# A change to a kernel

A Trainium2 kernel in raw Bass. Each change is traced through the code before it is run; then its result is given, and at the end why.

## The inputs

From the reference program:

~~~python
kernel_name = 'mk_adj_preln_d1_adj_r2_a96294'
_drawn_inputs = setup_inputs
def setup_inputs(seed: int=0):
    np.random.seed(seed)
    _w = jnp.asarray
    def _rec_inputs():
        import jax
        import jax.numpy as jnp
        _gk = jax.random.key(seed)
        x = -0.0005207 + 1.001 * jax.random.normal(jax.random.fold_in(_gk, 1), (4096, 128), jnp.float32)
        _a = jax.random.bernoulli(jax.random.fold_in(_gk, 2), 0.00195312, (4096, 4096))
        adj = _a.astype(jnp.int32)
        return (x, adj)
    x, adj = _rec_inputs()
    def _L0_gnn_setup():
        import jax, jax.numpy as jnp
        import numpy as np
        MIN_NORM = 1e-15
        EPS = 1e-07
        MASK_FILL = -9000000000000000.0
        def logmap0(x, c):
            K = 1.0 / c
            sqrtK = K ** 0.5
            y = x[:, 1:]
            y_norm = jnp.clip(jnp.linalg.norm(y, axis=-1, keepdims=True), MIN_NORM)
            theta = jnp.clip(x[:, :1] / sqrtK, 1.0 + EPS)
            res = sqrtK * jnp.arccosh(theta) * y / y_norm
            return jnp.concatenate([jnp.zeros_like(x[:, :1]), res], axis=1)
        def proj(x, c):
            K = 1.0 / c
            y = x[:, 1:]
            x0 = jnp.sqrt(K + jnp.sum(y * y, axis=-1, keepdims=True))
            return jnp.concatenate([x0, y], axis=1)
        def expmap0(u, c):
            K = 1.0 / c
            sqrtK = K ** 0.5
            x = u[:, 1:]
            x_norm = jnp.clip(jnp.linalg.norm(x, axis=-1, keepdims=True), MIN_NORM)
            theta = x_norm / sqrtK
            res = jnp.concatenate([sqrtK * jnp.cosh(theta), sqrtK * jnp.sinh(theta) * x / x_norm], axis=1)
            return proj(res, c)
        key = jax.random.key(seed)
        k1, k2, k3, k4, k5 = jax.random.split(key, 5)
        N, D_in, D_out = (4096, 128, 128)
        x = jax.random.normal(k1, (N, D_in), dtype=jnp.float32)
        adj = jax.random.randint(k2, (N, N), 0, 2, dtype=jnp.int32)
        W_gcn = jax.random.normal(k3, (D_in - 1, D_out - 1), dtype=jnp.float32)
        std_w = 1.414 * (2.0 / (D_out + D_out)) ** 0.5
        W_att = jax.random.normal(k4, (D_out, D_out), dtype=jnp.float32) * std_w
        std_a = 1.414 * (2.0 / (2 * D_out + 1)) ** 0.5
        a_att = jax.random.normal(k5, (2 * D_out, 1), dtype=jnp.float32) * std_a
        return {'x': x, 'adj': adj, 'k': 1, 'W_gcn': W_gcn, 'W_att': W_att, 'a_att': a_att}
    _L0_gnn_all = _L0_gnn_setup()
    _L0_gnn_in = {k: v for k, v in _L0_gnn_all.items() if k in ('W_gcn', 'W_att', 'a_att')}
    del _L0_gnn_all
    return {'x': x, 'adj': adj, 'L0_gnn_W_gcn': _L0_gnn_in['W_gcn'], 'L0_gnn_W_att': _L0_gnn_in['W_att'], 'L0_gnn_a_att': _L0_gnn_in['a_att']}
def setup_inputs(seed=0):
    import zlib
    import numpy as np
    out = dict(_drawn_inputs(seed))
    spreads = {}
    factors = {}
    for name, (base, spread) in spreads.items():
        noise = np.random.default_rng([zlib.crc32(name.encode()), seed]).standard_normal(out[name].shape)
        drawn = base * np.exp(spread * noise) if base else spread * noise
        out[name] = jnp.asarray(drawn.astype(out[name].dtype))
    for name, factor in factors.items():
        out[name] = (out[name] * factor).astype(out[name].dtype)
    return out
~~~

## The kernel

This version passes the check below. Parts that the changes do not touch are left out, as marked.

~~~python
import math
from contextlib import ExitStack
import concourse.bass as bass
from concourse import mybir
N, D = 4096, 128
P = 128
NB = N // P
HALF = 512
TILE = 2048
HT = TILE // 2
WIDE_B, SLIM_B = 8, 4
WIDE_N, SLIM_N = 3, 2
CHUNKS = WIDE_N + SLIM_N
WT = NB // 2
ST = NB // 4
TILES = WIDE_N * WT + SLIM_N * ST
SLOTS = WT
MASKS = 4
UNITS = 2 * WIDE_N + SLIM_N
QB = HALF // P
QN = NB // QB
XG = 4
GB = NB // XG
LN_EPS = 1e-5
EPS = 2.0 ** -23
S_EPS = math.sqrt(EPS * (EPS + 2.0))
NORM2_MIN = 1e-30
ROOT_SCALE = 2.0 ** 40
HALF_ROOT = 2.0 ** -21
MASK_FILL = -9000000000000000.0
SHIFT = 60.0
RANGE_LIMIT = 125.0
SPLIT_SCALE = 512.0
V = {n: i + 1 for i, n in enumerate(
    ["rden", "em0", "y0", "em1", "y1", "lift", "one_q", "re", "quot", "root", "xp", "rxp", "u", "m",
     "w", "ryn", "f", "ns", "re2", "quot2", "root2", "rn", "ren",
     "diff", "F", "hsum", "col0", "o0", "o1"])}
A = {n: i + 1 for i, n in enumerate(
    ["acc", "e0", "e1", "q", "ln1", "exp1", "ln_w", "sig", "ssq", "ln2", "exp2", "exp_n"])}
NV, NA = len(V), len(A)
STAGES = 8
WIDE_STAGES = {5: [0], 6: [1], 8: [2], 9: [3], 10: [4], 13: [5], 14: [6], 15: [7]}
SLIM_STAGES = [
    {1: [0], 2: [1], 3: [2], 4: [3, 4], 6: [5], 7: [6, 7]},
    {1: [0], 2: [1], 3: [2], 4: [3, 4], 6: [5], 7: [6, 7]}]
def build(nc, x, adj_t, w_gcn, w_gcn_t, w_att, w_att_t, a2, out):
    f32, bf16, f16, i32 = mybir.dt.float32, mybir.dt.bfloat16, mybir.dt.float16, mybir.dt.int32
    ALU, ACT, AX = mybir.AluOpType, mybir.ActivationFunctionType, mybir.AxisListType
    x_blocks = x.rearrange("(p b) d -> p b d", b=NB)
    out_blocks = out.rearrange("(p b) d -> p b d", b=NB)
    halves = adj_t.rearrange("t p (h n) -> t h p n", h=2)
    with ExitStack() as ctx:
        def sb(name, shape, dt):
            return ctx.enter_context(nc.sbuf_tensor(name, shape, dt))
        def sem(name):
            return ctx.enter_context(nc.semaphore(name))
        raw = sb("raw", [P, SLOTS, TILE], i32)
        xs = sb("xs", [P, NB, D], f32)
        H = sb("H", [P, NB, D], f32)
# ... lines 60 to 66 left out
        def prep(width):
            used[0] += width
            return arena[:, used[0] - width:used[0]]
        def raw_f32(first, slots):
            return raw[:, first:first + slots, :].rearrange("p s n -> p (s n)").bitcast(f32)
        z = raw_f32(SLOTS - 6, 2).rearrange("p (b d) -> p b d", d=D)
        sqz = raw_f32(SLOTS - 4, 2).rearrange("p (b d) -> p b d", d=D)
# ... lines 74 to 76 left out
        E = sb("E", [P, WIDE_B, D], f32)
        y = sb("y", [P, WIDE_B, D], f32)
        sq, sig = E, y
        mean_rest = y[0:1, 0:3, :]
        empty = E[0:1, :, :].rearrange("o b d -> o (b d)").bitcast(bf16)
# ... lines 82 to 93 left out
        col = {n: prep(NB) for n in
               ["msum", "mean", "d", "m2", "ve", "lv", "r0", "rstd", "u1", "zq", "acosh1", "r",
                "wq", "n2", "dd", "ln_n", "e_n", "re_n", "root_n", "en", "ren", "sh2", "ch", "rch",
                "u", "w", "acosh2", "rn", "rw"]}
        col |= {n: sb("c_" + n, [P, NB], f32) for n in ["gr", "t", "p", "f"]}
        pair = prep(2 * NB).rearrange("p (a b) -> p a b", a=2)
# ... lines 100 to 107 left out
        small = {n: sb("s_" + n, [P, WIDE_B], f32) for n in
                 ["rden", "q", "xp", "rxp", "u", "m", "w", "acosh", "ryn", "f", "ssq", "ns",
                  "ln2", "e2", "re2", "quot2", "root2", "rn", "en", "ren", "diff", "F", "hsum"]}
        sp = sb("sp", [P, 2, WIDE_B], f32)
        sp_e = sb("sp_e", [P, 2, WIDE_B], f32)
# ... lines 113 to 117 left out
        mixG = raw_f32(3, 1)
        pG = mixG[:, 0:HALF].rearrange("p (b j) -> p b j", b=SLIM_B)
        pTG = mixG[:, HALF:2 * HALF]
        accG = mixG[:, 2 * HALF:3 * HALF]
        hG = mixG[:, 3 * HALF:3 * HALF + D]
        sG = raw_f32(8, 8).rearrange("p (b j) -> p b j", b=SLIM_B)
        tG = sb("tG", [P, 2], f32)
        nmG = sb("nmG", [P, SLIM_B], f32)
        def psum(name, shape):
            return ctx.enter_context(nc.psum_tensor(name, shape, f32))
        acc_wide = psum("acc_wide", [P, 2, HALF])
        Z = psum("Z", [P, 2, QB, D])
# ... lines 130 to 137 left out
        raw_in = [sem(f"raw_in{s}") for s in range(SLOTS)]
        stored = sem("stored")
        x_again = sem("x_again")
        att_t_in = sem("att_t_in")
# ... lines 142 to 180 left out
        mrow_done = sem("mrow_done")
        tail_dve = sem("tail_dve")
        tail_act = sem("tail_act")
        tail_mm = sem("tail_mm")
        tail_flag = sem("tail_flag")
# ... lines 186 to 197 left out
        block = ctx.enter_context(nc.Block())
        @block.sync
        def _(eng):
            def load_x(g):
                G = slice(g * GB, (g + 1) * GB)
                eng.dma_start(xs[:, G, :], x_blocks[:, G, :]).then_inc(x_in[g], 16)
            load_x(0)
            load_x(1)
            eng.dma_start(waT[:, :], w_att_t).then_inc(att_t_in, 16)
            eng.dma_start(a2s[:, :], a2).then_inc(att_t_in, 16)
            load_x(2)
            eng.wait_ge(zero_done, 3)
            eng.dma_start(wgT[1:P, 1:P], w_gcn_t).then_inc(gcn_in, 16)
            eng.dma_start(wg[1:P, 1:P], w_gcn).then_inc(gcn_in, 16)
            load_x(3)
            eng.dma_start(wa[1:P, 1:P], w_att[1:P, 1:P]).then_inc(att_in, 16)
            def load(tile, s):
                eng.dma_start(raw[:, s, :], adj_t[tile]).then_inc(raw_in[s], 16)
            def store(chunk, first, blocks):
                eng.wait_ge(tail_dve, NV * (chunk + 1))
                B = slice(first, first + blocks)
                eng.dma_start(out_blocks[:, B, :], xs[:, B, :]).then_inc(stored, 16)
            for s in range(SLOTS - 6):
                load(s, s)
            eng.wait_ge(tp_done, QN)
            eng.wait_ge(roots_ready, 1)
            for s in range(SLOTS - 6, SLOTS - 2):
                load(s, s)
            eng.wait_ge(sqH_done, QN + 1)
            for s in range(SLOTS - 2, SLOTS):
                load(s, s)
            with eng.Fori(1, WIDE_N) as c:
                for k in range(WT):
                    eng.wait_ge(masked, c * WT - WT + k + 1)
                    load(c * WT + k, k)
            for s in range(SLOTS):
                tile = WIDE_N * WT + s
                eng.wait_ge(masked, tile - SLOTS + 1)
                load(tile, s)
                if s == 0:
                    store(0, 0, WIDE_B)
            for c in range(1, WIDE_N):
                store(c, c * WIDE_B, WIDE_B)
            for c in range(SLIM_N):
                store(WIDE_N + c, WIDE_N * WIDE_B + c * SLIM_B, SLIM_B)
            eng.wait_ge(stored, 16 * CHUNKS)
            eng.wait_ge(wide_done, 1)
            go = eng.value_load(wide[0:1, 0:1], min_val=0, max_val=1)
            with eng.If(go == 1):
                eng.dma_start(xs[:, :, :], x_blocks).then_inc(x_again, 16)
                def unit(u, first, sides):
                    n = len(sides)
                    with eng.Fori(0, WT // n) as k:
                        for i, side in enumerate(sides):
                            eng.wait_ge(g_free, u * WT + k * n + (i + 1))
                            eng.dma_start(rawG, halves[first + k, side]).then_inc(g_raw, 16)
                    eng.wait_ge(tail_dve, u * NV + NV * (CHUNKS + 1))
                    eng.dma_start(out_blocks[:, bass.ds(u * SLIM_B, SLIM_B), :],
                                  xs[:, bass.ds(u * SLIM_B, SLIM_B), :]).then_inc(stored, 16)
                with eng.Fori(0, WIDE_N) as c:
                    for h in range(2):
                        unit(c * 2 + h, c * WT, [h])
                with eng.Fori(0, SLIM_N) as c:
                    unit(c + 2 * WIDE_N, c * ST + WIDE_N * WT, [0, 1])
                eng.wait_ge(stored, 16 * (CHUNKS + UNITS))
        def Z_block(n, b):
            return Z[:, b // (n // 2), b % (n // 2), :]
        def tail_vector(eng, stages, n, block0, c, extra=0):
            s = {k: v[:, 0:n] for k, v in small.items()}
            vb, ab = c * NV + extra * NV, c * NA + extra * NA
            halves_of = [range(h * n // 2, (h + 1) * n // 2) for h in range(2)]
            def own(name):
                eng.wait_ge(tail_dve, vb + V[name])
            def step(ins):
                ins.then_inc(tail_dve, 1)
            if 0 in stages:
                eng.wait_ge(tail_mm, c + extra + 1)
                step(eng.reciprocal(s["rden"].rearrange("p (h b) -> p h b", h=2), Z[:, :, 0:n // 2, 0]))
            if 1 in stages:
                for h, blocks in enumerate(halves_of):
                    eng.wait_ge(tail_act, ab + A[f"e{h}"])
                    B = slice(blocks[0], blocks[-1] + 1)
                    step(eng.tensor_scalar(out=E[:, B, :], in0=E[:, B, :], scalar1=1.0, scalar2=-1.0,
                                           op0=ALU.min, op1=ALU.add))
                    own(f"em{h}")
                    for b in blocks:
                        ins = eng.scalar_tensor_tensor(out=y[:, b, :], in0=Z_block(n, b), scalar=s["rden"][:, b:b + 1],
                                                       in1=E[:, b, :], op0=ALU.mult, op1=ALU.max)
                    step(ins)
            if 2 in stages:
                eng.wait_ge(tail_act, ab + A["q"])
                step(eng.tensor_scalar(out=sp[:, 0, 0:n], in0=s["q"], scalar1=NORM2_MIN, scalar2=ROOT_SCALE,
                                       op0=ALU.max, op1=ALU.mult))
                step(eng.tensor_scalar(out=sp[:, 1, 0:n], in0=s["q"], scalar1=1.0, scalar2=None, op0=ALU.add))
            if 3 in stages:
                eng.wait_ge(tail_act, ab + A["exp1"])
                step(eng.reciprocal(sp_r[:, :, 0:n], sp_e[:, :, 0:n]))
                own("re")
                step(eng.tensor_tensor(sp_r[:, :, 0:n], sp[:, :, 0:n], sp_r[:, :, 0:n], op=ALU.mult))
                own("quot")
                step(eng.tensor_tensor(sp_s[:, :, 0:n], sp_e[:, :, 0:n], sp_r[:, :, 0:n], op=ALU.add))
                own("root")
                step(eng.tensor_scalar(out=s["xp"], in0=sp_s[:, 1, 0:n], scalar1=0.5, scalar2=1.0,
                                       op0=ALU.mult, op1=ALU.add))
                own("xp")
                step(eng.reciprocal(s["rxp"], s["xp"]))
                own("rxp")
                step(eng.tensor_tensor(s["u"], s["q"], s["rxp"], op=ALU.mult))
                step(eng.tensor_scalar(out=s["m"], in0=sp_s[:, 0, 0:n], scalar1=HALF_ROOT, scalar2=S_EPS,
                                       op0=ALU.mult, op1=ALU.max))
                own("m")
                step(eng.scalar_tensor_tensor(out=s["w"], in0=s["u"], scalar=EPS, in1=s["m"],
                                              op0=ALU.max, op1=ALU.add))
                step(eng.reciprocal(s["ryn"], sp_s[:, 0, 0:n]))
            if 4 in stages:
                eng.wait_ge(tail_act, ab + A["ln_w"])
                own("ryn")
                step(eng.scalar_tensor_tensor(out=s["f"], in0=s["acosh"], scalar=1.0 / HALF_ROOT,
                                              in1=s["ryn"], op0=ALU.mult, op1=ALU.mult))
            if 5 in stages:
                eng.wait_ge(tail_act, ab + A["ssq"])
                step(eng.tensor_scalar(out=s["ns"], in0=s["ssq"], scalar1=NORM2_MIN, scalar2=ROOT_SCALE,
                                       op0=ALU.max, op1=ALU.mult))
            if 6 in stages:
                eng.wait_ge(tail_act, ab + A["exp2"])
                step(eng.reciprocal(s["re2"], s["e2"]))
                own("re2")
                step(eng.tensor_tensor(s["quot2"], s["ns"], s["re2"], op=ALU.mult))
                own("quot2")
                step(eng.tensor_tensor(s["root2"], s["e2"], s["quot2"], op=ALU.add))
                own("root2")
                step(eng.reciprocal(s["rn"], s["root2"]))
            if 7 in stages:
                eng.wait_ge(tail_act, ab + A["exp_n"])
                step(eng.reciprocal(s["ren"], s["en"]))
                own("ren")
                step(eng.tensor_tensor(s["diff"], s["en"], s["ren"], op=ALU.subtract))
                own("diff")
                step(eng.scalar_tensor_tensor(out=s["F"], in0=s["diff"], scalar=0.5 / HALF_ROOT, in1=s["rn"],
                                              op0=ALU.mult, op1=ALU.mult))
                step(eng.tensor_tensor(s["hsum"], s["en"], s["ren"], op=ALU.add))
                own("hsum")
                rows = xs[:, bass.ds(block0, n), :]
                if extra:
                    eng.wait_ge(x_again, 16)
                step(eng.scalar_tensor_tensor(out=rows[:, :, 0], in0=s["hsum"], scalar=0.5, in1=rows[:, :, 0],
                                              op0=ALU.mult, op1=ALU.add))
                for blocks in halves_of:
                    for b in blocks:
                        ins = eng.scalar_tensor_tensor(out=rows[:, b, 1:D], in0=sig[:, b, 1:D],
                                                       scalar=s["F"][:, b:b + 1], in1=rows[:, b, 1:D],
                                                       op0=ALU.mult, op1=ALU.add)
                    step(ins)
        def tail_scalar(eng, n, acc_src, acc_sem, acc_val, c, extra=0):
            s = {k: v[:, 0:n] for k, v in small.items()}
            vb, ab = c * NV + extra * NV, c * NA + extra * NA
            halves_of = [range(h * n // 2, (h + 1) * n // 2) for h in range(2)]
            def step(ins):
                ins.then_inc(tail_act, 1)
            if extra or not isinstance(c, int) or c > 0:
                eng.wait_ge(tail_mm, c + extra)
            eng.wait_ge(acc_sem, acc_val)
            step(eng.activation(accS[:, 0:n * P], acc_src, ACT.Copy))
            eng.wait_ge(tail_dve, vb + V["rden"])
            for blocks in halves_of:
                for b in blocks:
                    ins = eng.activation(E[:, b, :], Z_block(n, b), ACT.Exp, scale=s["rden"][:, b:b + 1])
                step(ins)
            for h, blocks in enumerate(halves_of):
                eng.wait_ge(tail_dve, vb + V[f"y{h}"])
                for b in blocks:
                    ins = eng.activation(sq[:, b, 1:D], y[:, b, 1:D], ACT.Square, accum_out=s["q"][:, b:b + 1])
            step(ins)
            eng.wait_ge(tail_dve, vb + V["one_q"])
            step(eng.activation(sp_e[:, :, 0:n], sp[:, :, 0:n], ACT.Ln))
            eng.wait_ge(tail_act, ab + A["ln1"])
            step(eng.activation(sp_e[:, :, 0:n], sp_e[:, :, 0:n], ACT.Exp, scale=0.5))
            eng.wait_ge(tail_dve, vb + V["w"])
            step(eng.activation(s["acosh"], s["w"], ACT.Ln, bias=1.0))
            eng.wait_ge(tail_dve, vb + V["f"])
            for b in range(n):
                ins = eng.activation(sig[:, b, :], y[:, b, :], ACT.Sigmoid, scale=s["f"][:, b:b + 1])
            step(ins)
            eng.wait_ge(tail_act, ab + A["sig"])
            for b in range(n):
                ins = eng.activation(sq[:, b, 1:D], sig[:, b, 1:D], ACT.Square, accum_out=s["ssq"][:, b:b + 1])
            step(ins)
            eng.preload_act_table_set("natural_log_exp_and_others")
            eng.wait_ge(tail_dve, vb + V["ns"])
            step(eng.activation(s["ln2"], s["ns"], ACT.Ln))
            eng.wait_ge(tail_act, ab + A["ln2"])
            step(eng.activation(s["e2"], s["ln2"], ACT.Exp, scale=0.5))
            eng.wait_ge(tail_dve, vb + V["root2"])
            step(eng.activation(s["en"], s["root2"], ACT.Exp, scale=HALF_ROOT))
        def tail_flags(eng, n, c, extra=0):
            eng.wait_ge(tail_act, c * NA + (extra * NA + A["acc"]))
            eng.tensor_scalar(out=empty[:, 0:n * P], in0=accS[0:1, 0:n * P], scalar1=0.0,
                              scalar2=None, op0=ALU.is_equal).then_inc(tail_flag, 1)
        def tail_tensor(eng, n, c, extra=0):
            eng.wait_ge(tail_act, c * NA + (extra * NA + A["acc"]))
            for b in range(n):
                nc.tensor.matmul(Z_block(n, b), accS[:, b * P:(b + 1) * P], wa[:, :],
                                 start=(b % (n // 2) == 0), stop=False)
            eng.wait_ge(tail_flag, c + extra + 1)
            for b in range(n):
                for i in range(3):
                    last = nc.tensor.matmul(Z_block(n, b), empty[:, b * P:(b + 1) * P], mean_parts[:, i, :],
                                            start=False, stop=(b % (n // 2) == n // 2 - 1 and i == 2))
            last.then_inc(tail_mm, 1)
        @block.gpsimd
        def _(eng):
# ... lines 409 to 414 left out
                              base=0, pattern=[[-1, P]], channel_multiplier=1).then_inc(ident_done, 1)
            eng.memset(ones_row[:, :], 1.0).then_inc(const_done, 1)
            eng.memset(inv_n[:, :], 1.0 / N).then_inc(const_done, 1)
            eng.wait_ge(zero_done, 3)
            eng.memset(wa[0:1, 0:1], 1.0).then_inc(const_done, 1)
            for u in range(QN):
                B = slice(u * QB, (u + 1) * QB)
                eng.wait_ge(z_done, u + 1)
                eng.tensor_tensor(sqz[:, B, :], z[:, B, :], z[:, B, :], op=ALU.mult).then_inc(sqz_done, 1)
            eng.wait_ge(mrow_copied, 1)
            for i in range(3):
                if i > 0:
                    eng.tensor_tensor(mean_rest[:, i, :], mean_rest[:, i - 1, :], mean_parts[:, i - 1, :],
                                      op=ALU.subtract).then_inc(mrow_done, 1)
                    eng.wait_ge(mrow_done, 2 * i)
                eng.tensor_copy(mean_parts[:, i, :], mean_rest[:, i, :]).then_inc(mrow_done, 1)
                if i < 2:
                    eng.wait_ge(mrow_done, 2 * i + 1)
            for c in range(CHUNKS):
                tail_flags(eng, WIDE_B if c < WIDE_N else SLIM_B, c)
            eng.wait_ge(wide_done, 1)
            go = eng.value_load(wide[0:1, 0:1], min_val=0, max_val=1)
            with eng.If(go == 1):
                for u in range(UNITS):
                    tail_flags(eng, SLIM_B, u, CHUNKS)
        @block.vector
        def _(eng):
            c = col
            n = [0]
            last = [prep_dve, 0]
            def step(ins, signal=None):
                n[0] += signal is None
                last[:] = [signal, 1] if signal is not None else [prep_dve, n[0]]
                ins.then_inc(last[0], 1)
            def settle():
                eng.wait_ge(last[0], last[1])
            def mul(dst, a, b):
                step(eng.tensor_tensor(dst, a, b, op=ALU.mult))
            for g in range(XG):
                G = slice(g * GB, (g + 1) * GB)
# ... lines 455 to 457 left out
                settle()
                step(eng.tensor_tensor(c["msum"][:, G], stats[:, G, 1], stats[:, G, 4], op=ALU.add))
                settle()
                step(eng.tensor_scalar(out=c["mean"][:, G], in0=c["msum"][:, G], scalar1=0.5, scalar2=None, op0=ALU.mult))
# ... lines 462 to 473 left out
            step(eng.tensor_tensor(c["d"][:, :], stats[:, :, 1], stats[:, :, 4], op=ALU.subtract))
            step(eng.tensor_tensor(c["m2"][:, :], stats[:, :, 2], stats[:, :, 5], op=ALU.add))
            settle()
            mul(c["d"][:, :], c["d"][:, :], c["d"][:, :])
            settle()
            step(eng.scalar_tensor_tensor(out=c["ve"][:, :], in0=c["d"][:, :], scalar=D / 4.0, in1=c["m2"][:, :],
                                          op0=ALU.mult, op1=ALU.add))
            settle()
            step(eng.tensor_scalar(out=c["ve"][:, :], in0=c["ve"][:, :], scalar1=1.0 / D, scalar2=LN_EPS,
                                   op0=ALU.mult, op1=ALU.add), variance_ready)
            for g in range(XG):
                G = slice(g * GB, (g + 1) * GB)
                eng.wait_ge(sqz_done, 2 * g + 2)
                step(eng.tensor_reduce(out=c["zq"][:, G], in_=sqz[:, G, 1:D], axis=AX.X, op=ALU.add))
            eng.wait_ge(prep_act, PA["rstd0"])
            mul(c["d"][:, :], c["r0"][:, :], c["r0"][:, :])
# ... lines 490 to 492 left out
            step(eng.tensor_scalar(out=c["d"][:, :], in0=c["d"][:, :], scalar1=-0.5, scalar2=1.5,
                                   op0=ALU.mult, op1=ALU.add))
            settle()
            mul(c["rstd"][:, :], c["d"][:, :], c["r0"][:, :])
# ... lines 497 to 499 left out
            step(eng.tensor_scalar(out=c["u1"][:, :], in0=c["u1"][:, :], scalar1=1.0 + EPS, scalar2=-1.0,
                                   op0=ALU.max, op1=ALU.add))
            settle()
            step(eng.scalar_tensor_tensor(out=pair[:, 0, :], in0=c["u1"][:, :], scalar=2.0, in1=c["u1"][:, :],
                                          op0=ALU.add, op1=ALU.mult))
            settle()
            mul(c["zq"][:, :], c["zq"][:, :], c["rstd"][:, :])
# ... lines 507 to 511 left out
            for g in range(XG - 1):
                G = slice(g * GB, (g + 1) * GB)
                eng.wait_ge(sqH_done, 2 * g + 2)
                step(eng.tensor_reduce(out=c["wq"][:, G], in_=sqH[:, G, 1:D], axis=AX.X, op=ALU.add))
            eng.wait_ge(prep_act, PA["pair"])
            step(eng.reciprocal(pair_r[:, :, :], pair_e[:, :, :]))
            settle()
            mul(pair_r[:, :, :], pair[:, :, :], pair_r[:, :, :])
            settle()
            step(eng.tensor_tensor(pair_r[:, :, :], pair_e[:, :, :], pair_r[:, :, :], op=ALU.add))
            settle()
            step(eng.scalar_tensor_tensor(out=c["w"][:, :], in0=pair_r[:, 0, :], scalar=0.5, in1=c["u1"][:, :],
                                          op0=ALU.mult, op1=ALU.add), acosh1_ready)
            step(eng.reciprocal(c["rn"][:, :], pair_r[:, 1, :]))
            eng.wait_ge(sqH_done, QN)
            G = slice((XG - 1) * GB, NB)
            eng.tensor_reduce(out=c["wq"][:, G], in_=sqH[:, G, 1:D], axis=AX.X, op=ALU.add).then_inc(sqH_done, 1)
            eng.wait_ge(prep_act, PA["acosh1"])
            step(eng.scalar_tensor_tensor(out=c["r"][:, :], in0=c["acosh1"][:, :], scalar=1.0 / HALF_ROOT,
                                          in1=c["rstd"][:, :], op0=ALU.mult, op1=ALU.mult))
            settle()
            mul(c["r"][:, :], c["r"][:, :], c["rn"][:, :])
            settle()
            eng.wait_ge(sqH_done, QN + 1)
# ... lines 536 to 545 left out
            settle()
            step(eng.tensor_tensor(c["root_n"][:, :], c["e_n"][:, :], c["re_n"][:, :], op=ALU.add), root_n_ready)
            settle()
            step(eng.reciprocal(c["rn"][:, :], c["root_n"][:, :]))
            eng.wait_ge(prep_act, PA["en"])
            step(eng.reciprocal(c["ren"][:, :], c["en"][:, :]))
            settle()
            step(eng.tensor_tensor(c["sh2"][:, :], c["en"][:, :], c["ren"][:, :], op=ALU.subtract))
            step(eng.tensor_tensor(c["ch"][:, :], c["en"][:, :], c["ren"][:, :], op=ALU.add))
            settle()
            step(eng.tensor_scalar(out=c["ch"][:, :], in0=c["ch"][:, :], scalar1=0.5, scalar2=1.0,
                                   op0=ALU.mult, op1=ALU.add))
            settle()
            step(eng.reciprocal(c["rch"][:, :], c["ch"][:, :]))
# ... lines 560 to 566 left out
            step(eng.scalar_tensor_tensor(out=c["w"][:, :], in0=c["u"][:, :], scalar=EPS, in1=c["w"][:, :],
                                          op0=ALU.max, op1=ALU.add), acosh2_ready)
            eng.wait_ge(prep_act, PA["acosh2"])
            step(eng.scalar_tensor_tensor(out=c["gr"][:, :], in0=c["acosh2"][:, :], scalar=1.0 / HALF_ROOT,
                                          in1=c["rn"][:, :], op0=ALU.mult, op1=ALU.mult))
            settle()
            step(eng.tensor_tensor(c["gr"][:, :], c["gr"][:, :], c["r"][:, :], op=ALU.mult), gr_ready)
# ... lines 574 to 583 left out
            step(eng.tensor_scalar(out=shift[:, :], in0=misc[:, 256:257], scalar1=-1.0, scalar2=SHIFT,
                                   op0=ALU.mult, op1=ALU.add), shift_ready)
            step(eng.tensor_copy(spread[:, :], misc[:, 257:258]))
            settle()
            step(eng.tensor_tensor(spread[:, :], misc[:, 256:257], spread[:, :], op=ALU.add))
            settle()
            eng.tensor_scalar(out=wide[:, :], in0=spread[:, :], scalar1=RANGE_LIMIT, scalar2=None,
# ... lines 591 to 599 left out
            def mask_tile(s, loads, tile, source_blocks):
                eng.wait_ge(raw_in[s], loads)
                if tile is not None:
                    eng.wait_ge(mm_done, tile - MASKS + 1)
                if len(source_blocks) == 2:
                    parts = [(slice(0, 2), j, b) for j, b in enumerate(source_blocks)]
                else:
                    parts = [(i // 2, i % 2, b) for i, b in enumerate(source_blocks)]
                for h, j, b in parts:
                    ins = eng.tensor_scalar(out=mask[:, s % MASKS, h, j, :], in0=rawv[:, s, h, j, :],
                                            scalar1=0.0, scalar2=w_bf[:, b:b + 1], op0=ALU.is_gt, op1=ALU.mult)
                ins.then_inc(masked, 1)
            for k in range(WT):
                eng.wait_ge(hi_done, k + 1)
                for b in (2 * k, 2 * k + 1):
                    eng.scalar_tensor_tensor(out=lo[:, b, :], in0=H[:, b, :], scalar=c["f"][:, b:b + 1],
                                             in1=hi[:, b, :], op0=ALU.mult, op1=ALU.subtract)
                mask_tile(k, 16, k if k >= MASKS else None, (2 * k, 2 * k + 1))
            with eng.Fori(1, WIDE_N) as m:
                for k in range(WT):
                    mask_tile(k, m * 16 + 16, m * WT + k, (2 * k, 2 * k + 1))
                    if k in WIDE_STAGES:
                        tail_vector(eng, WIDE_STAGES[k], WIDE_B, m * WIDE_B - WIDE_B, m - 1)
            for i in range(SLIM_N):
                for k in range(ST):
                    mask_tile(i * ST + k, 16 * (WIDE_N + 1), WIDE_N * WT + i * ST + k,
                              tuple(range(4 * k, 4 * k + 4)))
                    if k in SLIM_STAGES[i] and i == 0:
                        tail_vector(eng, SLIM_STAGES[i][k], WIDE_B, (WIDE_N - 1) * WIDE_B, WIDE_N - 1)
                    elif k in SLIM_STAGES[i]:
                        tail_vector(eng, SLIM_STAGES[i][k], SLIM_B, WIDE_N * WIDE_B, WIDE_N)
            tail_vector(eng, range(STAGES), SLIM_B, NB - SLIM_B, CHUNKS - 1)
            eng.wait_ge(wide_done, 1)
            go = eng.value_load(wide[0:1, 0:1], min_val=0, max_val=1)
            with eng.If(go == 1):
                eng.nop().then_inc(g_free, 1)
                def unit(u):
                    with eng.Fori(0, WT) as k:
                        eng.wait_ge(g_raw, u * (16 * WT) + k * 16 + 16)
                        eng.tensor_copy(tG[:, :], c["t"][:, bass.ds(k * 2, 2)]).then_inc(g_step, 1)
                        eng.tensor_scalar(out=fillG, in0=rawG, scalar1=0.0, scalar2=MASK_FILL,
                                          op0=ALU.is_le, op1=ALU.mult).then_inc(g_step, 1)
                        eng.wait_ge(g_step, u * (3 * WT) + k * 3 + 2)
                        for j in range(2):
                            ins = eng.tensor_scalar(out=eG[:, j, :], in0=rawG[:, j * HALF:(j + 1) * HALF], scalar1=0.0,
                                                    scalar2=tG[:, j:j + 1], op0=ALU.is_gt, op1=ALU.mult)
                        ins.then_inc(g_step, 1)
                        eng.wait_ge(g_step, u * (3 * WT) + k * 3 + 3)
                        eng.nop().then_inc(g_free, 1)
                        eng.tensor_tensor(eG, eG, fillG.rearrange("p (j i) -> p j i", j=2), op=ALU.add).then_inc(g_e, 1)
                        eng.wait_ge(g_tp, u * WT + k + 1)
                        for b in range(SLIM_B):
                            ins = eng.tensor_copy(sG[:, b, bass.ds(k * (2 * P), 2 * P)], tpG[b][:, 0:2 * P])
                        ins.then_inc(g_max, 1)
                    eng.wait_ge(g_max, u * (WT + 1) + WT)
                    eng.tensor_reduce(out=nmG[:, :], in_=sG, axis=AX.X, op=ALU.max, negate=True).then_inc(g_max, 1)
                    eng.wait_ge(g_exp, u + 1)
                    eng.memset(accG, 0.0).then_inc(g_acc, 1)
                    with eng.Fori(0, NB) as b:
                        eng.tensor_copy(pG, sG[:, :, bass.ds(b * P, P)]).then_inc(g_col, 1)
                        eng.tensor_copy(hG, H[:, bass.ds(b, 1), :].rearrange("p a d -> p (a d)")).then_inc(g_col, 1)
                        eng.wait_ge(g_colT, u * NB + b + 1)
                        eng.tensor_copy(pTG, spare[:, :]).then_inc(g_pT, 1)
                        eng.wait_ge(g_mm, u * NB + b + 1)
                        eng.wait_ge(g_acc, u * (NB + 1) + b + 1)
                        eng.tensor_tensor(accG, acc_slim[0][:, :], accG, op=ALU.add).then_inc(g_acc, 1)
                    tail_vector(eng, range(STAGES), SLIM_B, u * SLIM_B, u, CHUNKS)
                with eng.Fori(0, WIDE_N) as m:
                    for h in range(2):
                        unit(m * 2 + h)
                with eng.Fori(0, SLIM_N) as m:
                    unit(m + 2 * WIDE_N)
        @block.scalar
        def _(eng):
            c = col
            done = []
            def step(ins, name):
                done.append(name)
                assert PA[name] == len(done)
                ins.then_inc(prep_act, 1)
            def own(name):
                eng.wait_ge(prep_act, PA[name])
            def copy_H(u):
                B = slice(u * QB, (u + 1) * QB)
                eng.wait_ge(zw_done, u + 1)
                eng.activation(H[:, B, :], zw_ring[u % 3].rearrange("p (b d) -> p b d", d=D),
                               ACT.Copy).then_inc(H_done, 1)
            def square_H(u):
                B = slice(u * QB, (u + 1) * QB)
                eng.wait_ge(H_done, u + 1)
                eng.activation(sqH[:, B, :], H[:, B, :], ACT.Square).then_inc(sqH_done, 1)
            U = QN
            eng.preload_act_table_set("natural_log_exp_and_others")
            def copy_zT(u):
                B = slice(u * QB, (u + 1) * QB)
                eng.wait_ge(tp_done, u + 1)
                eng.activation(zT[:, B, :], tp_ring[u % 4].rearrange("p (b d) -> p b d", d=D),
                               ACT.Copy).then_inc(zT_done, 1)
# ... lines 698 to 700 left out
            for u in range(U):
# ... lines 702 to 706 left out
                if u == U - 3:
                    eng.wait_ge(variance_ready, 1)
                    step(eng.activation(c["lv"][:, :], c["ve"][:, :], ACT.Ln), "ln_ve")
                    own("ln_ve")
                    step(eng.activation(c["r0"][:, :], c["lv"][:, :], ACT.Exp, scale=-0.5), "rstd0")
            square_H(U - 1)
            eng.wait_ge(roots_ready, 1)
            step(eng.activation(pair_e[:, :, :], pair[:, :, :], ACT.Ln), "ln_pair")
            own("ln_pair")
            step(eng.activation(pair_e[:, :, :], pair_e[:, :, :], ACT.Exp, scale=0.5), "pair")
            eng.wait_ge(acosh1_ready, 1)
            step(eng.activation(c["acosh1"][:, :], c["w"][:, :], ACT.Ln, bias=1.0), "acosh1")
            eng.wait_ge(n2_ready, 1)
            step(eng.activation(c["ln_n"][:, :], c["n2"][:, :], ACT.Ln), "ln_n")
            own("ln_n")
            step(eng.activation(c["e_n"][:, :], c["ln_n"][:, :], ACT.Exp, scale=0.5), "e_n")
            eng.wait_ge(root_n_ready, 1)
            step(eng.activation(c["en"][:, :], c["root_n"][:, :], ACT.Exp, scale=HALF_ROOT), "en")
            eng.wait_ge(acosh2_ready, 1)
            step(eng.activation(c["acosh2"][:, :], c["w"][:, :], ACT.Ln, bias=1.0), "acosh2")
            def scale_rows(first, last):
                for b in range(first, last):
                    ins = eng.activation(H[:, b, 1:D], H[:, b, 1:D], ACT.Copy, scale=c["gr"][:, b:b + 1])
                ins.then_inc(H_scaled, last - first)
            eng.wait_ge(gr_ready, 1)
            scale_rows(0, 4)
# ... lines 733 to 737 left out
            for k in range(WT):
# ... lines 739 to 741 left out
                for b in (2 * k, 2 * k + 1):
                    ins = eng.activation(hi[:, b, :], H[:, b, :], ACT.Copy, scale=c["f"][:, b:b + 1])
                ins.then_inc(hi_done, 1)
            eng.wait_ge(hsum_done, 1)
# ... lines 746 to 750 left out
            with eng.Fori(1, WIDE_N) as m:
                tail_scalar(eng, WIDE_B, wide_acc, mm_done, m * WT + WT, m)
            for i in range(SLIM_N):
                tail_scalar(eng, SLIM_B, acc_slim[i][:, :], mm_done, WIDE_N * WT + (i + 1) * ST, WIDE_N + i)
            eng.wait_ge(wide_done, 1)
            go = eng.value_load(wide[0:1, 0:1], min_val=0, max_val=1)
            with eng.If(go == 1):
                def unit(u):
                    eng.wait_ge(g_max, u * (WT + 1) + (WT + 1))
                    for b in range(SLIM_B):
                        ins = eng.activation(sG[:, b, :], sG[:, b, :], ACT.Exp, bias=nmG[:, b:b + 1])
                    ins.then_inc(g_exp, 1)
                    tail_scalar(eng, SLIM_B, accG, g_acc, u * (NB + 1) + (NB + 1), u, CHUNKS)
                with eng.Fori(0, WIDE_N) as m:
                    for h in range(2):
# ... lines 766 to 769 left out
        def _(eng):
# ... lines 771 to 773 left out
            def transpose_z(u):
                eng.wait_ge(z_done, u + 1)
                if u >= 4:
                    eng.wait_ge(zT_done, u - 3)
                for b in range(QB):
                    ins = nc.tensor.transpose(tp_ring[u % 4][:, b * P:(b + 1) * P], z[:, u * QB + b, :], ident[:, :])
                ins.then_inc(tp_done, 1)
            def product(u):
                eng.wait_ge(zT_done, u + 1)
                if u >= 3:
                    eng.wait_ge(H_done, u - 2)
                for b in range(QB):
                    ins = nc.tensor.matmul(zw_ring[u % 3][:, b * P:(b + 1) * P], zT[:, u * QB + b, :], wg[:, :],
                                           start=True, stop=True)
                ins.then_inc(zw_done, 1)
            U = QN
# ... lines 790 to 808 left out
            def tile(s, tile_no, source_blocks, banks):
                eng.wait_ge(masked, tile_no + 1)
                for i, b in enumerate(source_blocks):
                    for part in (hi, lo):
                        for h in range(len(banks)):
                            m = mask[:, s % MASKS, h, i, :] if len(banks) == 2 else mask[:, s % MASKS, i // 2, i % 2, :]
                            ins = nc.tensor.matmul(banks[h], part[:, b, :], m, start=(part is hi and b == 0),
                                                   stop=(part is lo and b == NB - 1))
                ins.then_inc(mm_done, 1)
# ... lines 818 to 828 left out
            with eng.Fori(1, WIDE_N) as m:
                eng.wait_ge(tail_act, m * NA - (NA - A["acc"]))
                for k in range(WT):
                    tile(k, m * WT + k, (2 * k, 2 * k + 1), wide_banks)
# ... lines 833 to 843 left out
                def unit(u):
                    with eng.Fori(0, WT) as k:
                        eng.wait_ge(g_e, u * WT + k + 1)
                        for b in range(SLIM_B):
                            for j in range(2):
                                ins = nc.tensor.transpose(tpG[b][:, j * P:(j + 1) * P],
                                                          eG[:, j, b * P:(b + 1) * P], ident[:, :])
                        ins.then_inc(g_tp, 1)
                    with eng.Fori(0, NB) as b:
                        eng.wait_ge(g_col, u * (2 * NB) + b * 2 + 2)
                        for q in range(SLIM_B):
                            ins = nc.tensor.transpose(spare[:, q * P:(q + 1) * P], pG[:, q, :], ident[:, :])
                        ins.then_inc(g_colT, 1)
                        eng.wait_ge(g_pT, u * NB + b + 1)
                        nc.tensor.matmul(acc_slim[0][:, :], hG, pTG, start=True, stop=True).then_inc(g_mm, 1)
                    tail_tensor(eng, SLIM_B, u, CHUNKS)
# ... lines 860 to 864 left out
PA = {n: i + 1 for i, n in enumerate(
    ["ln_ve", "rstd0", "ln_pair", "pair", "acosh1", "ln_n", "e_n", "en", "acosh2", "p"])}
_INS = ["x", "adj_t", "w_gcn", "w_gcn_t", "w_att", "w_att_t", "a2"]
def kernel(**inputs):
# ... lines 869 to 888 left out
    for name in _INS:
        a = _np.ascontiguousarray(host[name])
        arrays[f"in_{name}_dram"] = a
        args.append(nc.dram_tensor(f"in_{name}_dram", a.shape, _mybir.dt.from_np(a.dtype), kind="ExternalInput").ap())
    args.append(nc.dram_tensor("out_0_dram", (N, D), _mybir.dt.float32, kind="ExternalOutput").ap())
# ... lines 894 to 897 left out
~~~

## The check

Each version is built for the chip and then run in the instruction-level simulator with its race detector on. The run must end, and the outputs must be finite and agree with the reference within bounds. A version can fail by a data race, a semaphore race, a deadlock, NaN or inf, wrong values, a read of memory that it has not written, or a refusal by the build. The simulator fills memory that was never written with NaN and refuses most reads of bytes that still belong to an earlier tile.

## Change 1, to the kernel above

~~~diff
--- before.py
+++ after.py
@@ -33,10 +33,10 @@
 SPLIT_SCALE = 512.0
 V = {n: i + 1 for i, n in enumerate(
     ["rden", "em0", "y0", "em1", "y1", "lift", "one_q", "re", "quot", "root", "xp", "rxp", "u", "m",
-     "w", "ryn", "f", "ns", "re2", "quot2", "root2", "rn", "ren",
-     "diff", "F", "hsum", "col0", "o0", "o1"])}
+     "w", "ryn", "f", "ssq", "ns", "re2", "quot2", "root2", "rn", "ren",
+     "diff", "hsum", "F", "col0", "o0", "o1"])}
 A = {n: i + 1 for i, n in enumerate(
-    ["acc", "e0", "e1", "q", "ln1", "exp1", "ln_w", "sig", "ssq", "ln2", "exp2", "exp_n"])}
+    ["acc", "e0", "e1", "q", "ln1", "exp1", "ln_w", "sig0", "sig1", "ln2", "exp2", "exp_n"])}
 NV, NA = len(V), len(A)
 STAGES = 8
 WIDE_STAGES = {5: [0], 6: [1], 8: [2], 9: [3], 10: [4], 13: [5], 14: [6], 15: [7]}
@@ -213,8 +213,8 @@
             eng.dma_start(wa[1:P, 1:P], w_att[1:P, 1:P]).then_inc(att_in, 16)
             def load(tile, s):
                 eng.dma_start(raw[:, s, :], adj_t[tile]).then_inc(raw_in[s], 16)
-            def store(chunk, first, blocks):
-                eng.wait_ge(tail_dve, NV * (chunk + 1))
+            def store(chunk, first, blocks, step="o1"):
+                eng.wait_ge(tail_dve, NV * chunk + V[step])
                 B = slice(first, first + blocks)
                 eng.dma_start(out_blocks[:, B, :], xs[:, B, :]).then_inc(stored, 16)
             for s in range(SLOTS - 6):
@@ -238,9 +238,11 @@
                     store(0, 0, WIDE_B)
             for c in range(1, WIDE_N):
                 store(c, c * WIDE_B, WIDE_B)
-            for c in range(SLIM_N):
+            for c in range(SLIM_N - 1):
                 store(WIDE_N + c, WIDE_N * WIDE_B + c * SLIM_B, SLIM_B)
-            eng.wait_ge(stored, 16 * CHUNKS)
+            for h in range(2):
+                store(CHUNKS - 1, NB - SLIM_B + h * SLIM_B // 2, SLIM_B // 2, step=f"o{h}")
+            eng.wait_ge(stored, 16 * (CHUNKS + 1))
             eng.wait_ge(wide_done, 1)
             go = eng.value_load(wide[0:1, 0:1], min_val=0, max_val=1)
             with eng.If(go == 1):
@@ -315,7 +317,14 @@
                 step(eng.scalar_tensor_tensor(out=s["f"], in0=s["acosh"], scalar=1.0 / HALF_ROOT,
                                               in1=s["ryn"], op0=ALU.mult, op1=ALU.mult))
             if 5 in stages:
-                eng.wait_ge(tail_act, ab + A["ssq"])
+                for h, blocks in enumerate(halves_of):
+                    eng.wait_ge(tail_act, ab + A[f"sig{h}"])
+                    for b in blocks:
+                        ins = eng.scalar_tensor_tensor(out=sq[:, b, 1:D], in0=sig[:, b, 1:D], scalar=1.0,
+                                                       in1=sig[:, b, 1:D], op0=ALU.mult, op1=ALU.mult,
+                                                       accum_out=s["ssq"][:, b:b + 1])
+                step(ins)
+                own("ssq")
                 step(eng.tensor_scalar(out=s["ns"], in0=s["ssq"], scalar1=NORM2_MIN, scalar2=ROOT_SCALE,
                                        op0=ALU.max, op1=ALU.mult))
             if 6 in stages:
@@ -332,16 +341,16 @@
                 step(eng.reciprocal(s["ren"], s["en"]))
                 own("ren")
                 step(eng.tensor_tensor(s["diff"], s["en"], s["ren"], op=ALU.subtract))
+                step(eng.tensor_tensor(s["hsum"], s["en"], s["ren"], op=ALU.add))
                 own("diff")
                 step(eng.scalar_tensor_tensor(out=s["F"], in0=s["diff"], scalar=0.5 / HALF_ROOT, in1=s["rn"],
                                               op0=ALU.mult, op1=ALU.mult))
-                step(eng.tensor_tensor(s["hsum"], s["en"], s["ren"], op=ALU.add))
-                own("hsum")
                 rows = xs[:, bass.ds(block0, n), :]
                 if extra:
                     eng.wait_ge(x_again, 16)
                 step(eng.scalar_tensor_tensor(out=rows[:, :, 0], in0=s["hsum"], scalar=0.5, in1=rows[:, :, 0],
                                               op0=ALU.mult, op1=ALU.add))
+                own("F")
                 for blocks in halves_of:
                     for b in blocks:
                         ins = eng.scalar_tensor_tensor(out=rows[:, b, 1:D], in0=sig[:, b, 1:D],
@@ -375,13 +384,10 @@
             eng.wait_ge(tail_dve, vb + V["w"])
             step(eng.activation(s["acosh"], s["w"], ACT.Ln, bias=1.0))
             eng.wait_ge(tail_dve, vb + V["f"])
-            for b in range(n):
-                ins = eng.activation(sig[:, b, :], y[:, b, :], ACT.Sigmoid, scale=s["f"][:, b:b + 1])
-            step(ins)
-            eng.wait_ge(tail_act, ab + A["sig"])
-            for b in range(n):
-                ins = eng.activation(sq[:, b, 1:D], sig[:, b, 1:D], ACT.Square, accum_out=s["ssq"][:, b:b + 1])
-            step(ins)
+            for blocks in halves_of:
+                for b in blocks:
+                    ins = eng.activation(sig[:, b, :], y[:, b, :], ACT.Sigmoid, scale=s["f"][:, b:b + 1])
+                step(ins)
             eng.preload_act_table_set("natural_log_exp_and_others")
             eng.wait_ge(tail_dve, vb + V["ns"])
             step(eng.activation(s["ln2"], s["ns"], ACT.Ln))
@@ -430,7 +436,7 @@
                 eng.tensor_copy(mean_parts[:, i, :], mean_rest[:, i, :]).then_inc(mrow_done, 1)
                 if i < 2:
                     eng.wait_ge(mrow_done, 2 * i + 1)
-            for c in range(CHUNKS):
+            for c in range(CHUNKS - 1):
                 tail_flags(eng, WIDE_B if c < WIDE_N else SLIM_B, c)
             eng.wait_ge(wide_done, 1)
             go = eng.value_load(wide[0:1, 0:1], min_val=0, max_val=1)
@@ -628,6 +634,7 @@
                         tail_vector(eng, SLIM_STAGES[i][k], WIDE_B, (WIDE_N - 1) * WIDE_B, WIDE_N - 1)
                     elif k in SLIM_STAGES[i]:
                         tail_vector(eng, SLIM_STAGES[i][k], SLIM_B, WIDE_N * WIDE_B, WIDE_N)
+            tail_flags(eng, SLIM_B, CHUNKS - 1)
             tail_vector(eng, range(STAGES), SLIM_B, NB - SLIM_B, CHUNKS - 1)
             eng.wait_ge(wide_done, 1)
             go = eng.value_load(wide[0:1, 0:1], min_val=0, max_val=1)
~~~

### Trace

1. The diff, hunk by hunk.
 - V gains `ssq` before `ns`, and `hsum` moves ahead of `F`. A replaces `sig`, `ssq` by `sig0`, `sig1`.
 - `store` gets a step name and waits `NV * chunk + V[step]`.
 - The last chunk is stored in two halves. The plain wait becomes `16 * (CHUNKS + 1)`.
 - Stage 5: the square-sum of `sig` moves to the vector engine, writing `sq` (= E) and `ssq`.
 - Stage 7: `hsum` is issued before `own("diff")`, `own("hsum")` goes, and `own("F")` comes after `col0`.
 - `tail_scalar`: Sigmoid runs in two halves, each with an increment. The ACT Square for `ssq` and its wait go.
 - gpsimd makes flags for chunks 0..3, and vector makes them for chunk 4, incrementing `tail_flag`.

2. Numbering. V: rden 1, em0 2, y0 3, em1 4, y1 5, lift 6, one_q 7, re 8, quot 9, root 10, xp 11, rxp 12, u 13, m 14, w 15, ryn 16, f 17, ssq 18, ns 19, re2 20, quot2 21, root2 22, rn 23, ren 24, diff 25, hsum 26, F 27, col0 28, o0 29, o1 30, so NV = 30. The `step` calls of stages 0..7 occur in exactly that order. A: acc 1, e0 2, e1 3, q 4, ln1 5, exp1 6, ln_w 7, sig0 8, sig1 9, ln2 10, exp2 11, exp_n 12, so NA stays 12. ACT makes one increment per Sigmoid half, two in all, in place of sig and ssq. The counts agree.

3. Stores. Chunk 4 waits 4*30+29 = 149 for o0 and 150 for o1. With n = 4, o0 covers blocks 0..1, and the first store covers rows 28..29. Column 0 was written at 148, below 149. The stored total is 3 wide + 1 slim + 2 = 6, and 16*6 = 96 is awaited. In the `If`, 8 more stores make 14, while `16 * (CHUNKS + UNITS)` asks for 13. That final wait is one store short, but only when `go == 1`. The lines that compute `spread` are partly left out, so whether the branch runs is not settled here.

4. Sigmoid and the moved square. `sig` is y and `sq` is E. ACT writes y half 0, increments to 8, then writes half 1. DVE waits `sig0` and reads only half 0, then waits `sig1`; the halves are disjoint. DVE overwrites E, last written by ACT's first Square, whose `q` increment precedes `sig0`. `step(ins)` marks only the last block, but ScalarE and VectorE queues are strict FIFO by the Trainium skill's PSUM page. `own("ssq")` then precedes `ns`. Two SBUF inputs from partition 0 start in one quadrant, and E, y and `ssq` are SBUF fp32. The Trainium skill describes accumulator outputs on VectorE but does not give the reduction of `scalar_tensor_tensor`; a sum is the intended reading.

5. Does the next chunk's `empty`, an alias of E, collide with the DVE square? `tail_flags(c+1)` waits `tail_act` acc(c+1). ACT reached that after `ln2` of chunk c, which waited `ns`, which came after `own("ssq")`. The chain closes it for gpsimd's flags on chunks 1..3 and vector's on chunk 4.

6. Two engines now increment `tail_flag`. gpsimd gives 1..4 and vector gives 5. Before its flag, vector ran chunk 3 stage 0, which waits `tail_mm` at 4; PE made that increment after `tail_flag >= 4`. So the fifth increment is ordered after the fourth. In the branch, gpsimd's next flag waits tail_act 5*12+1 = 61, after all of chunk 4.

7. Can the vector flag deadlock? It waits tail_act 4*12+1 = 49. ACT needs mm_done 64, tail_mm 4 and chunk 3's vector stages. All the masks and SLIM_STAGES[1] stages 0..7 stand earlier in the vector program. PE then gets tail_flag 5 and gives tail_mm 5, which stage 0 awaits. No cycle. The write of bf16 `empty` from fp32 `accS` is SBUF to SBUF, legal on DVE. ACT's later write of E waits `rden`, which follows tail_mm 5.

8. Stage 7, first trip (chunk 0, vb = 0). The instructions are: `ren` (24), `own("ren")`, `diff` (25), `hsum` (26), `own("diff")` = wait 25, `F` (27), then `col0` reading `in0=s["hsum"]`, then `own("F")` = wait 27. What orders `col0` after the write of `hsum`? The only waits between are 25, which `diff` alone meets. The wait for 26, `own("hsum")`, was removed, and the wait for 27, which would cover 26, comes after `col0`. The `x_again` wait exists only with `extra` and concerns a DMA.

9. Does DVE program order close this? The VectorE page says the DRAIN does not make a same-engine read-after-write safe, and that a semaphore is one way to remove the stale read. It also records that one intervening DVE op removes the measured staleness, and `F` does stand between. That is a hardware timing observation, not a wait. For an ordering check based on semaphores, the start of `col0` is not tied to the completion of `hsum`. In-order completion would make 27 imply 26, but nothing waits for 27 before `col0`.

10. Test against similar reads. `w` reads `u` two instructions back, and `own("m")` (14) covers `u` (13). The `y` loop reads `rden` (1) after `own("em0")` (2). The printed `wq` reduce is followed by a wait on `sqH_done` QN+1. In the printed vector chains examined, each such read has a covering wait. `hsum` to `col0` is now one that has none.

11. Middle trip, chunk 2 (vb = 60): the wait is 85, `hsum` gives 86, and `col0` reads without 86. Last, chunk 4 (vb = 120): the wait is 145 and `hsum` gives 146. The gap repeats on every chunk. `o0` reads `F` after 27, which closes that side.

12. Ranking. The unguarded read of `s["hsum"]` by `col0` occurs on every chunk and is the first fault met, on SBUF with the race detector on. The short `stored` count matters only in the branch. The doubt is whether the detector accepts the intervening `F` as order. The forecast is a data race.

Verdict before the run: it fails with a data race (chance of passing: 27 in 100).

### Result

The version failed with a data race.

~~~text
RaceCondition: Single-core race (core 0)
READ(s_hsum) without proper synchronization with prior op WRITE(s_hsum) which is DVE instruction #269, but this READ is only synchronized with DVE instructions through #268.
Prior Instruction I-1066 : DVE TensorTensor out=[dt.float32@s_hsum_set:[[8, 128], [1, 8]]] in=[dt.float32@s_en_set:[[8, 128], [1, 8]], dt.float32@s_ren_set:[[8, 128], [1, 8]]] op=AluOpType.add  update:S[tail_dve]++1
Current Instruction I-1081 : DVE TensorScalarPtr out=[dt.float32@xs_set:R[DVE_tmp_1079][[4096, 128], [128, 8]]] in=[dt.float32@s_hsum_set:[[8, 128], [1, 8]], 0.5, dt.float32@xs_set:R[DVE_tmp_1079][[4096, 128], [128, 8]]] op0=AluOpType.mult reverse0=False op1=AluOpType.add reverse1=False apply_transpose=False is_tensor_scalar_addr=False is_scalar_tensor_tensor=True is_tensor_tensor_scan=False negate_second_output=False  update:S[tail_dve]++1
~~~

## Trying a fix

Steps 8 and 11 found it: I-1081 is `col0`, I-1066 is `hsum`, DVE instruction #269, and `own("diff")` reaches only #268. `col0` needs `own("hsum")` in front. Step 3 found the final `stored` wait short: 5 + 1 + 8 stores make 14.

~~~diff
--- before.py
+++ after.py
@@ -262,5 +262,5 @@
                 with eng.Fori(0, SLIM_N) as c:
                     unit(c + 2 * WIDE_N, c * ST + WIDE_N * WT, [0, 1])
-                eng.wait_ge(stored, 16 * (CHUNKS + UNITS))
+                eng.wait_ge(stored, 16 * (CHUNKS + 1 + UNITS))
         def Z_block(n, b):
             return Z[:, b // (n // 2), b % (n // 2), :]
@@ -346,4 +346,5 @@
                 step(eng.scalar_tensor_tensor(out=s["F"], in0=s["diff"], scalar=0.5 / HALF_ROOT, in1=s["rn"],
                                               op0=ALU.mult, op1=ALU.mult))
+                own("hsum")
                 rows = xs[:, bass.ds(block0, n), :]
                 if extra:
~~~

The wait for 26 ties `col0` to `hsum`, while `own("F")` stays behind `col0` as the change wanted. No increment is added, so `NV` stays 30 and no new deadlock can arise: DVE has already issued `hsum`. The branch's wait becomes 224, which 14 stores reach. What remains is whether `accum_out` of `scalar_tensor_tensor` gives a sum, and any fault after the first trip. A pass is likely. Chance of passing: 80 in 100.

The patched version passed the check.

The run confirms that the added `own("hsum")` removes the race and that the outputs agree with the reference; the patched version was not run on a chip. The patch cures the fault: `col0` now waits for its operand's writer, and gives up only its freedom to start before that. Moving `own("F")` ahead of `col0` would also cover `hsum`, but would hold `col0` for `F`. The `stored` edit was not tested alone.

## Why change 1 failed

The rule, from the message and the Trainium skill's VectorE page, is that program order on the vector engine does not by itself make a read-after-write safe; the check asks for a wait or an explicit drain that covers the writer. Before the change, `own("hsum")` directly before the rows protected this read.

Whether a chip would be harmed is unclear: that page measures stale reads between consecutive DVE ops, and one intervening op removed them; here `F` stands between.

The trace in hindsight. The forecast of a data race was right. Step 8 decided it and holds. Step 12's doubt, whether the checker accepts the intervening `F` as order, is settled: it does not. Step 4's doubt about the reduction of `scalar_tensor_tensor` is eased by the pass, since the outputs agree with the reference. The second fault of step 3 is real by count, and the patched version waits for `CHUNKS + 1 + UNITS`; whether that branch ran is not shown. Steps 6 and 7 rest partly on left-out calls of `tail_tensor`.

To carry over. When same-engine instructions are reordered and a wait is removed or moved, check for each operand that a wait or an explicit drain before the read covers its own writer, the wait directly by count or through a chain of waits by way of another engine; a wait for the instruction before that writer does not.
